# A change to a kernel

A Trainium2 kernel in raw Bass. Each change is traced through the code before it is run; then its result is given, and at the end why.

## The inputs

From the reference program:

~~~python
kernel_name = 'mk_adj_preln_d1_adj_r2_a1c786'
_drawn_inputs = setup_inputs
def setup_inputs(seed: int=0):
    np.random.seed(seed)
    _w = jnp.asarray
    def _rec_inputs():
        import jax
        import jax.numpy as jnp
        _gk = jax.random.key(seed)
        x = -0.0005207 + 1.001 * jax.random.normal(jax.random.fold_in(_gk, 1), (8, 1024, 64), jnp.float32)
        _a = jax.random.bernoulli(jax.random.fold_in(_gk, 2), 0.0078125, (8, 1024, 1024))
        adj = _a.astype(jnp.int32)
        return (x, adj)
    x, adj = _rec_inputs()
    def _L0_gnn_setup():
        import jax, jax.numpy as jnp
        import numpy as np
        B, M, D, H, NBT = (128, 128, 64, 8, 5)
        NEG_SLOPE = 0.2
        key = jax.random.key(seed)
        ks = jax.random.split(key, 10)
        s = 1.0 / np.sqrt(D)
        sp = 1.0 / np.sqrt(D * H)
        return {'atom_embeddings': jax.random.normal(ks[0], (B, M, D), dtype=jnp.float32), 'edges': jax.random.randint(ks[1], (B, M, M), 0, NBT, dtype=jnp.int32), 'Wq': jax.random.normal(ks[2], (D, D * H), dtype=jnp.float32) * s, 'bq': jnp.zeros((D * H,), dtype=jnp.float32), 'Wk': jax.random.normal(ks[3], (D, D * H), dtype=jnp.float32) * s, 'bk': jnp.zeros((D * H,), dtype=jnp.float32), 'Wv': jax.random.normal(ks[4], (D, D * H), dtype=jnp.float32) * s, 'bv': jnp.zeros((D * H,), dtype=jnp.float32), 'edge_bias': jax.random.normal(ks[5], (NBT, H), dtype=jnp.float32) * 0.1, 'Wp': jax.random.normal(ks[6], (D * H, D), dtype=jnp.float32) * sp, 'bp': jnp.zeros((D,), dtype=jnp.float32)}
    _L0_gnn_all = _L0_gnn_setup()
    _L0_gnn_in = {k: v for k, v in _L0_gnn_all.items() if k in ('Wq', 'bq', 'Wk', 'bk', 'Wv', 'bv', 'edge_bias', 'Wp', 'bp')}
    del _L0_gnn_all
    return {'x': x, 'adj': adj, 'L0_gnn_Wq': _L0_gnn_in['Wq'], 'L0_gnn_bq': _L0_gnn_in['bq'], 'L0_gnn_Wk': _L0_gnn_in['Wk'], 'L0_gnn_bk': _L0_gnn_in['bk'], 'L0_gnn_Wv': _L0_gnn_in['Wv'], 'L0_gnn_bv': _L0_gnn_in['bv'], 'L0_gnn_edge_bias': _L0_gnn_in['edge_bias'], 'L0_gnn_Wp': _L0_gnn_in['Wp'], 'L0_gnn_bp': _L0_gnn_in['bp']}
def setup_inputs(seed=0):
    import zlib
    import numpy as np
    out = dict(_drawn_inputs(seed))
    spreads = {'L0_gnn_bq': (0.0, 0.8),
     'L0_gnn_bk': (0.0, 0.8),
     'L0_gnn_bv': (0.0, 0.1),
     'L0_gnn_bp': (0.0, 0.1)}
    factors = {'L0_gnn_edge_bias': 6.929}
    for name, (base, spread) in spreads.items():
        noise = np.random.default_rng([zlib.crc32(name.encode()), seed]).standard_normal(out[name].shape)
        drawn = base * np.exp(spread * noise) if base else spread * noise
        out[name] = jnp.asarray(drawn.astype(out[name].dtype))
    for name, factor in factors.items():
        out[name] = (out[name] * factor).astype(out[name].dtype)
    return out
~~~

## The kernel

This version passes the check below. Parts that the changes do not touch are left out, as marked.

~~~python
from contextlib import ExitStack
import concourse.bass as bass
from concourse import mybir
ALU = mybir.AluOpType
ACT = mybir.ActivationFunctionType
AX_X = mybir.AxisListType.X
F32 = mybir.dt.float32
F32R = mybir.dt.float32r
BF16 = mybir.dt.bfloat16
I32 = mybir.dt.int32
P = 128
NEG = -(2.0 ** 100)
# ... lines 13 to 15 left out
def preln_graph_attention(nc, x, adj, Wq, bq, Wk, bk, Wv, bv, edge_bias, Wp, bp, out):
    B, M, D = x.shape
    H = edge_bias.shape[1]
    assert (D, H, M, B % 2) == (64, 8, 1024, 0)
    TILES = B * M // P
    TPG = M // P
    MT = TPG // 2
    BLK = MT * P
    PAIRS = H // 2
    QSCALE = 1.0 / 8.0
    GQ = 16
    GPT = P // GQ
    CAP = 32
    SLOTS = TPG * CAP
# ... lines 30 to 36 stand in the diff
    x_tiles = x.rearrange("b (t p) d -> p (b t) d", p=P)
# ... lines 38 to 40 left out
    with ExitStack() as ctx, ExitStack() as prep, ExitStack() as fast:
# ... lines 42 to 45 left out
        ident = sb("ident", [P, P])
        q_bias = sb("q_bias", [P, H])
        u_rep = sb("u_rep", [P, 2, H, GQ], F32R)
        head_const = sb("head_const", [P, H])
        out_const = sb("out_const", [P, D])
# ... lines 51 to 54 left out
        temp = sb("temp", [P, 3712], F32, prep)
# ... lines 56 to 67 left out
        beta_pick = sb("beta_pick", [P, 2, CAP, GQ], F32, fast)
# ... lines 69 to 75 left out
        adj_bf = sb("adj_bf", [P, 2, M], BF16, fast)
        adj_t = sb("adj_t", [P, 2, TPG, P], F32R, fast)
# ... lines 78 to 83 left out
        w_pair = sb("w_pair", [P, PAIRS, P], F32, fast)
        o_pairs = sb("o_pairs", [P, 2, PAIRS, P], F32, fast)
        den_rows = sb("den_rows", [P, 2, P], F32, fast)
        both_halves = sb("both_halves", [P, D], F32R, fast)
        ones_r = sb("ones_r", [P, 2], F32R, fast)
        ident_bf = sb("ident_bf", [P, P], BF16, fast)
        groups = sb("groups", [P, GPT], BF16, fast)
# ... lines 91 to 93 left out
        same_q = sb("same_q", [P, GQ], F32, fast)
        same_h = sb("same_h", [P, H], F32, fast)
        head_rows = sb("head_rows", [P, 1], F32, fast)
        zeros = sb("zeros", [P, TPG * GPT], F32, fast)
        mask_bias = sb("mask_bias", [P, 1], F32, fast)
        cnt = sb("cnt", [P, 2, TPG * GPT], F32, fast)
# ... lines 100 to 112 left out
        flag_parts = sb("flag_parts", [P, 4], F32, fast)
# ... lines 114 to 141 left out
        wq_in, wk_in, wv_in = (temp[0:D, 512 * i:512 * i + 512] for i in range(3))
# ... lines 143 to 151 stand in the diff
        row_sum, row_var, row_std, row_rstd, square_sum = (row_stats[:, i] for i in range(5))
        bank = [ctx.enter_context(nc.psum_tensor(f"bank{i}", [P, 1024 if i < 2 else 512], F32)) for i in range(6)]
        score_banks = bank[0:2]
        turn_banks = bank[2:4]
        o_bank = bank[4]
# ... lines 157 to 163 stand in the diff
        plain_ready = sem("plain_ready")
        newton_steps = sem("newton_steps")
        heads_ready = sem("heads_ready")
        x_in = [sem(f"x_in{i}") for i in range(2)]
        ident_zero = sem("ident_zero")
        ident_ready = sem("ident_ready")
        ones_ready = sem("ones_ready")
        consts_ready = sem("consts_ready")
# ... lines 172 to 175 left out
        var_ready = sem("var_ready")
        rstd_ready = sem("rstd_ready")
        squares_ready = sem("squares_ready")
        std_ready = sem("std_ready")
# ... lines 180 to 182 left out
        w_turned = sem("w_turned")
        wT_ready = sem("wT_ready")
        bias_products = sem("bias_products")
        fold_ready = sem("fold_ready")
        hi_weights = sem("hi_weights")
        folded = sem("folded")
# ... lines 189 to 203 left out
        mask_copied = sem("mask_copied")
# ... lines 205 to 210 left out
        q_lo_ready = sem("q_lo_ready")
        beta_done = sem("beta_done")
        beta_picked = sem("beta_picked")
        beta_ready = sem("beta_ready")
# ... lines 215 to 245 left out
        flag_steps = sem("flag_steps")
# ... lines 247 to 251 left out
        def every(b, s, lag, period):
            p = pair(b, s, lag)
            return p // period if p is not None and p % period == 0 else None
        def tile(b, s, lag):
            return every(b, s, lag, 4)
        def piece(b, s, lag, count, stride=1):
# ... lines 258 to 262 left out
        def q_piece(b, s, lag):
# ... lines 264 to 266 left out
                    return y, i
# ... lines 268 to 274 stand in the diff
        def tiles_of(g):
            return slice(TPG * g, TPG * g + TPG)
# ... lines 277 to 281 left out
            return h_stack[:, M * (g % 2):M * (g % 2) + M]
# ... lines 283 to 288 stand in the diff
            return (2 * p + u) % (2 * RING)
        block = ctx.enter_context(nc.Block())
        def dense_programs():
            UNITS = 2 * H * MT
            A, Y, TURN, SUM, EXP = 3, 4, 5, 5, 6
            PV, DEN_INV, O_COPY, ROWS, NORM, ADD = 15, 18, 22, 24, 25, 26
            CONST = 22
            QT = 5
            TWO_IN = 2
            BETA = 54
            K0 = 32
# ... lines 300 to 343 left out
            def every(k, lag, period):
                return (k - lag) // period if k >= lag and (k - lag) % period == 0 else None
# ... lines 346 to 617 left out
                def step(b, k):
                    if runs(b, k - EXP):
                        exp(b, k - EXP)
                    if (k + QT) % 8 == 0 and runs(b, k + QT):
                        q_hi_parts(b, k + QT)
                    i = v_batch(b, k)
                    if i is not None:
                        copy_v(b, i)
                    if runs(b, k - SUM):
                        sum_exp(b, k - SUM)
# ... lines 628 to 854 left out
        def _(pool):
# ... lines 856 to 947 left out
            with pool.If(pool.value_load(other_kinds[0:1, 0:1]) > 0):
# ... lines 949 to 961 stand in the diff
                    for c in range(PAIRS):
                        pe.matmul(fold_banks[a][0:D, (D + 1) * c:(D + 1) * c + D + 1], wqT[rows, c, :], wkT[rows, c, :],
                                  start=True, stop=True)
# ... lines 965 to 983 stand in the diff
                last.then_inc(nl_turned, 1)
# ... lines 985 to 994 left out
            def q_bank_uses(b, s):
                t = tile(b, s, RANK)
# ... lines 997 to 1006 stand in the diff
                    yield mean_ready, b + g + 1
                g = every(b, s, VEC, PPG)
# ... lines 1009 to 1014 left out
            def free(uses, b, s, i):
                past = list(uses(b, s))[:i]
                while not past and (s > 0 or b > 0):
                    b, s = (b, s - 1) if s > K0 or b == 0 else (b - 1, K0 + PPG - 1)
                    past = list(uses(b, s))
                if past:
                    pe.wait_ge(*past[-1])
# ... lines 1022 to 1046 left out
            def gather_keys(b, t, f):
                n = TPG * b + t
                pe.wait_ge(onehot_ready, 4 * n + f + 1)
# ... lines 1050 to 1070 stand in the diff
                n, t = PPG * b + p, p // 4
                if later(n):
                    pe.wait_ge(nat_copied, n)
                for u in range(2):
                    keys = t_sb[:, t % 2, p % 4 * 2 + u].rearrange("p t j -> p (t j)")
# ... lines 1076 to 1090 left out
            def turn_adj(b, t, s):
                pe.wait_ge(adj_ready, TPG * b + t + 1)
                free(adj_bank_uses, b, s, 0)
                for k in range(TPG):
# ... lines 1095 to 1105 stand in the diff
                pe.wait_ge(used_ready, TPG * b + t + 1)
                free(q_bank_uses, b, s, 0)
                pe.matmul(q_bank[:, 0:TPG * GPT], lower[:, :], used[:, t % 2, :], start=True, stop=True)\
                    .then_inc(rank_done, 1)
# ... lines 1110 to 1120 left out
            def step(b, s):
# ... lines 1122 to 1130 left out
                due = piece(b, s, TFILL, 4)
# ... lines 1132 to 1182 stand in the diff
                    for k in range(TPG):
                        last = pe.matmul(misc[:, 0:2], natural_of(b + g)[:, k, :], ones_r[:, :], start=(k == 0), stop=(k == TPG - 1))
# ... lines 1185 to 1195 left out
                for j in range(2):
                    g = coming(b, s, TURN_H + 4 * j)
                    if g is not None:
                        pe.wait_ge(nl_lo, g + 1)
                        free(q_bank_uses, b, s, i)
                        turn_rows(g, j, misc)
# ... lines 1202 to 1227 stand in the diff
            pe.wait_ge(kinds_known, 1)
# ... lines 1229 to 1231 left out
        def _(act):
            for dst, src in ((wq_in, Wq), (wk_in, Wk), (wv_in, Wv)):
                act.dma_start(dst, src).then_inc(weights_in, 16)
            for i, src in enumerate((bq, bk, bv)):
                act.dma_start(vec_rows[PAIRS * i:PAIRS * i + PAIRS, :], src.rearrange("(c p) -> c p", p=P)).then_inc(weights_in, 16)
            act.dma_start(wp_in, Wp.rearrange("(c p) d -> p c d", p=P)).then_inc(wp_landed, 16)
            def squares(g):
                act.wait_ge(centered, g + 1)
                if g >= 1:
                    act.wait_ge(square_sums, g)
                nc.scalar.activation(x_sq[:, :, :], rows_of(g), ACT.Square).then_inc(squares_ready, 1)
            def high(g):
                act.wait_ge(h_ready, g + 1)
                if g >= 2:
                    act.wait_ge(t_filled, 4 * TPG * (g - 1))
                    act.wait_ge(col_sums, g - 1)
                nc.scalar.activation(natural_of(g)[:, :, 0:D], rows_of(g), ACT.Copy).then_inc(nl_hi, 1)
            def copy_turned(g, j, src):
                act.wait_ge(nl_turned, 2 * g + j + 1)
                if g >= 2 and j == 0:
                    act.wait_ge(q_filled, 16 * (g - 1))
# ... lines 1253 to 1270 stand in the diff
                for a in range(2):
                    parts = fold_banks[a][0:D, 0:260].rearrange("p (c d) -> p c d", d=D + 1)
                    for rows in both:
                        nc.scalar.activation(g_hi[rows].rearrange("p (c a) z d -> p a c z d", a=2)[:, a],
                                             parts[:, :, 0:D].unsqueeze(2).to_broadcast([D, PAIRS, 2, D]),
                                             ACT.Copy, scale=QSCALE).then_inc(hi_weights, 1)
# ... lines 1277 to 1288 stand in the diff
                if later(n, 2):
# ... lines 1290 to 1302 stand in the diff
                act.wait_ge(t_filled, 4 * n + f + 1)
# ... lines 1304 to 1323 left out
            def copy_natural(b, p):
# ... lines 1325 to 1328 left out
                nc.scalar.activation(nat_sb[:, t % 2, 2 * i:2 * i + 2, :, 0:D].rearrange("p u k d -> p (u k) d"),
                                     nat_bank[:, 0:256].rearrange("p (i d) -> p i d", d=D), ACT.Copy).then_inc(nat_copied, 1)
            def high_q(b, y, c):
                for a in range(2):
                    head, n = 2 * c + a, 4 * b + y
                    if a == 0:
                        act.wait_ge(q_filled, 4 * n + c + 1)
# ... lines 1336 to 1342 stand in the diff
                if p is not None:
# ... lines 1344 to 1347 left out
                due = piece(b, s, TFILL, 4)
# ... lines 1349 to 1361 stand in the diff
                    high_q(b, *due)
# ... lines 1363 to 1377 left out
                g = every(b, s, VEC, PPG)
# ... lines 1379 to 1392 stand in the diff
            act.wait_ge(kinds_known, 1)
# ... lines 1394 to 1396 left out
        def _(dve):
            def center(g):
                dve.wait_ge(x_in[g % 2], 16 * (g // 2 + 1))
                nc.vector.tensor_reduce(row_sum[:, tiles_of(g)], rows_of(g), AX_X, ALU.add).then_inc(sums_ready, 1)
                dve.wait_ge(sums_ready, g + 1)
                nc.vector.scalar_tensor_tensor(rows_of(g), row_sum[:, tiles_of(g)].unsqueeze(2).to_broadcast([P, TPG, D]),
                                               -1.0 / D, rows_of(g), ALU.mult, ALU.add).then_inc(centered, 1)
            def variance(g):
                dve.wait_ge(squares_ready, g + 1)
                nc.vector.tensor_reduce(square_sum[:, tiles_of(g)], x_sq[:, :, :], AX_X, ALU.add).then_inc(square_sums, 1)
                dve.wait_ge(square_sums, g + 1)
                nc.vector.tensor_scalar(row_var[:, tiles_of(g)], square_sum[:, tiles_of(g)], 1.0 / D, EPS, ALU.mult, ALU.add)\
                    .then_inc(var_ready, 1)
            def normed(g):
                dve.wait_ge(rstd_ready, g + 1)
                nc.vector.scalar_tensor_tensor(rows_of(g), rows_of(g), 0.0,
                                               row_rstd[:, tiles_of(g)].unsqueeze(2).to_broadcast([P, TPG, D]),
                                               ALU.max, ALU.mult).then_inc(h_ready, 1)
            def low(g):
                part = natural_of(g)
                dve.wait_ge(nl_hi, g + 1)
# ... lines 1418 to 1448 stand in the diff
                            g_hi_part, g_lo_part = (part[rows].rearrange("p (c a) z d -> p a z c d", a=2)[:, a, z]
                                                    for part in (g_hi, g_lo))
                            nc.vector.scalar_tensor_tensor(g_lo_part, parts[:, :, 0:D], QSCALE, g_hi_part.bitcast(F32),
                                                           ALU.mult, ALU.subtract)
# ... lines 1453 to 1480 stand in the diff
                dve.wait_ge(cnt_ready, n + 1)
                if later(n, 2):
                    dve.wait_ge(rank_done, n - 1)
                nc.vector.tensor_scalar(used[:, t % 2, :], cnt[:, t % 2, :], 1.0, None, ALU.min).then_inc(used_ready, 1)
            def take_ranks(b, t):
                n = TPG * b + t
                dve.wait_ge(rank_done, n + 1)
                if later(n, 2):
                    dve.wait_ge(onehot_ready, 4 * n - 4)
                dve.nop(nofuse=True)
                nc.vector.tensor_tensor_reduce(val[:, t % 2, :], q_bank[:, 0:TPG * GPT], used[:, t % 2, :], 1.0, 0.0,
                                               ALU.mult, ALU.max, val_max[:, t % TPG:t % TPG + 1]).then_inc(val_ready, 1)
            def low_q(b, y, c):
                for a in range(2):
# ... lines 1495 to 1508 stand in the diff
                nc.vector.tensor_reduce(beta[:, bass.ds(2 * PPG * b + 2 * PPG * g + CAP * half, CAP)],
                                        beta_pick[:, half], AX_X, ALU.add).then_inc(beta_ready, 1)
            def take_scores(b, p, u):
                n, t, i = PPG * b + p, p // 4, slot(p, u)
                if u == 0:
                    if p % 4 == 0:
                        dve.wait_ge(mask_in[t % 2], 16 * H * (MT * b + t // 2 + 1))
# ... lines 1516 to 1533 left out
            def step(b, s):
                p = pair(b, s, Y)
                if p is not None:
                    for u in range(2):
                        i = slot(p, u)
                        dve.wait_ge(a_ready, 2 * PPG * b + 2 * p + u + 1)
# ... lines 1540 to 1553 stand in the diff
                        cols = square_sums_adj[:, bass.ds(TPG * b + t - TPG + 1, TPG)]
# ... lines 1555 to 1558 left out
                due = q_piece(b, s, QFILL + 1)
# ... lines 1560 to 1579 stand in the diff
                    nc.vector.scalar_tensor_tensor(shift[:, cols], wmax[:, cols], -1.0, shift_neg[:, cols],
                                                   ALU.mult, ALU.min).then_inc(shift_ready, 1)
# ... lines 1582 to 1627 left out
            def flags(s):
                if s == K0 + 12:
                    dve.wait_ge(vals_noted, B)
# ... lines 1631 to 1653 stand in the diff
                            last = nc.vector.tensor_reduce(w_sum[rows, a, :], w_pair[heads, :, D * a:D * a + D]
# ... lines 1655 to 1680 left out
~~~

## The check

Each version is built for the chip and then run in the instruction-level simulator with its race detector on. The run must end, and the outputs must be finite and agree with the reference within bounds. A version can fail by a data race, a semaphore race, a deadlock, NaN or inf, wrong values, a read of memory that it has not written, or a refusal by the build. The simulator fills memory that was never written with NaN and refuses most reads of bytes that still belong to an earlier tile.

## Change 1, to the kernel above

~~~diff
--- before.py
+++ after.py
@@ -30,7 +30,7 @@
     PPG = 4 * TPG
     RING = 8
     LOAD, CONV, COUNT, TURN_A, USED, RANK, VAL, ONEHOT = 0, 4, 6, 5, 7, 8, 9, 9
-    MASK, MASK_OUT, MASK_IN, TFILL, QFILL, BETA, COLSUM, VEC = 10, 14, 15, 13, 9, 10, 18, 26
+    MASK, MASK_OUT, MASK_IN, TFILL, QFILL, BETA, COLSUM, VEC = 10, 14, 15, 13, 9, 14, 18, 26
     SCORE, A_LINE, Y, TURN, PV, X_ADD, MOVE_O, PROJ, NORM, SUM, OUT = 17, 19, 20, 21, 22, 24, 26, 31, 32, 34, 35
     K0 = 32
     X_LOAD, CENTER, SQUARES, VARIANCE, RSTD, NORMED, HIGH, LOW, TURN_H, STORE_H = 8, 19, 20, 21, 23, 29, 30, 31, 34, 39
@@ -143,9 +143,10 @@
         wp_in = temp[:, 1536:1792].rearrange("p (c d) -> p c d", c=PAIRS)
         wqT, wvT = (temp[:, 2048 + 256 * i:2304 + 256 * i].rearrange("p (c d) -> p c d", c=PAIRS) for i in range(2))
         wkT = temp[:, 3328:3588].rearrange("p (c d) -> p c d", c=PAIRS)
-        bq_col, bk_col, bv_col, bqk = (temp[:, 2816 + 4 * i:2820 + 4 * i] for i in range(4))
+        bq_col, bk_col, bv_col = (temp[:, 2816 + 4 * i:2820 + 4 * i] for i in range(3))
+        bqk = temp[:, 2904:2912]
         bp_row = temp[0:1, 2832:2896]
-        eb_row = temp[0:1, 2896:2904].rearrange("p (c a) -> p a c", a=2)
+        eb_row = temp[0:1, 2896:2904]
         ones = temp[:, 2944:3072]
         wp_bv = temp[:, 3072:3328].rearrange("p (c d) -> p c d", c=PAIRS)
         vec_rows = temp[0:3 * PAIRS, 1792:1920]
@@ -157,7 +158,7 @@
         misc = bank[5]
         halves4 = [score_banks[i // 2][:, 512 * (i % 2):512 * (i % 2) + 512] for i in range(4)]
         row_bank, turned_bank, t_bank, m_bank = halves4
-        fold_banks, value_banks = (row_bank, turned_bank), (turn_banks[1], turn_banks[0])
+        fold_banks, value_banks = (row_bank, turned_bank), (turned_bank, turn_banks[0])
         o_part, nat_bank, adj_bank, q_bank = turn_banks[0][:, 0:256], turn_banks[1], o_bank, misc
         weights_in = sem("weights_in")
         wp_landed = sem("wp_landed")
@@ -268,7 +269,7 @@
             return None
         def beta_piece(b, s, lag):
             for half in range(2):
-                g = every(b, s, lag + 4 * half, PPG)
+                g = every(b, s, lag + 8 * half, PPG)
                 if g is not None:
                     return g, half
             return None
@@ -283,6 +284,12 @@
         def coming(b, s, lag):
             g = every(b, s, lag, PPG)
             return b + g + 1 if g is not None and b + g + 1 < B else None
+        def first(b, t):
+            return b == 0 and t == 0
+        def q_dst(b, y, c):
+            return row_bank if b == 0 and y == 0 and c % 2 else misc
+        def beta_dst(g, half):
+            return turned_bank if g == 0 and half == 0 else misc
         def later(count, least=1):
             return not isinstance(count, int) or count >= least
         def slot(p, u):
@@ -949,13 +956,6 @@
                 dense_gpsimd(pool)
         @block.tensor
         def _(pe):
-            pe.wait_ge(weights_in, 16 * 6)
-            pe.wait_ge(ident_ready, 1)
-            for src, dst, c0 in ((wq_in, turn_banks[0], 0), (wk_in, turn_banks[0], 256), (wv_in, turn_banks[1], 0)):
-                for c in range(PAIRS):
-                    pe.transpose(dst[:, c0 + D * c:c0 + D * c + D], src[:, P * c:P * c + P], ident[0:D, 0:D])
-            pe.transpose(turn_banks[1][:, 256:268], vec_rows, ident[0:12, 0:12]).then_inc(w_turned, 1)
-            pe.wait_ge(wT_ready, 4)
             both = slice(0, D), slice(D, P)
             def fold_scores():
                 for a, rows in enumerate(both):
@@ -965,19 +965,22 @@
                         last = pe.matmul(fold_banks[a][0:D, 264 + c:265 + c], wkT[rows, c, 0:D], bq_col[rows, c:c + 1],
                                          start=True, stop=True)
                 last.then_inc(fold_ready, 1)
-            def fold_values():
+            def fold_constants():
                 pe.wait_ge(wp_landed, 16 * 3)
-                pe.wait_ge(ones_ready, 1)
-                pe.wait_ge(bias_products, PAIRS)
-                for a, rows in enumerate(both):
-                    for c in range(PAIRS):
-                        pe.matmul(value_banks[a][0:D, D * c:D * c + D], wvT[rows, c, :], wp_in[rows, c, :], start=True, stop=True)
-                    sums = value_banks[a][:, 328:332]
-                    pe.matmul(sums, ones[rows, :], bqk[rows, :], start=True, stop=False)
-                    pe.matmul(sums, ones[0:1, :], eb_row[:, a, :], start=False, stop=True)
+                pe.wait_ge(bias_products, 2)
+                sums = turn_banks[1][:, 0:H]
+                pe.matmul(sums, ones, bqk[:, :], start=True, stop=False)
+                pe.matmul(sums, ones[0:1, :], eb_row, start=False, stop=True).then_inc(fold_ready, 1)
+            def fold_values(a):
+                rows = both[a]
                 for c in range(PAIRS):
-                    pe.matmul(value_banks[0][:, 256:256 + D], ones, wp_bv[:, c, :], start=(c == 0), stop=False)
-                pe.matmul(value_banks[0][:, 256:256 + D], ones[0:1, :], bp_row, start=False, stop=True).then_inc(fold_ready, 1)
+                    last = pe.matmul(value_banks[a][0:D, D * c:D * c + D], wvT[rows, c, :], wp_in[rows, c, :], start=True, stop=True)
+                last.then_inc(fold_ready, 1)
+            def fold_output():
+                pe.wait_ge(bias_products, 2 + PAIRS)
+                for c in range(PAIRS):
+                    pe.matmul(value_banks[1][:, 256:256 + D], ones, wp_bv[:, c, :], start=(c == 0), stop=False)
+                pe.matmul(value_banks[1][:, 256:256 + D], ones[0:1, :], bp_row, start=False, stop=True).then_inc(fold_ready, 1)
             def turn_rows(g, j, dst):
                 for i in range(MT):
                     last = pe.transpose(dst[:, P * i:P * i + P], natural_of(g)[:, MT * j + i, :].bitcast(F32), ident[:, :])
@@ -997,10 +1000,10 @@
                 if t is not None:
                     yield val_ready, TPG * b + t + 1
                 due = beta_piece(b, s, BETA)
-                if due is not None:
+                if due is not None and beta_dst(b + due[0], due[1]) is misc:
                     yield beta_picked, 2 * (b + due[0]) + due[1] + 1
                 due = q_piece(b, s, QFILL)
-                if due is not None:
+                if due is not None and q_dst(b, *due) is misc:
                     yield q_lo_ready, 8 * (4 * b + due[0]) + 2 * due[1] + 2
                 g = every(b, s, COLSUM, PPG)
                 if g is not None:
@@ -1050,21 +1053,25 @@
                 g = b + t // TPG
                 if t % TPG == 0 and f == 0:
                     pe.wait_ge(nl_lo, g + 1)
-                if later(n) or f:
+                if first(b, t) and f == 0:
+                    pe.wait_ge(mask_copied, 4)
+                elif later(n) or f:
                     pe.wait_ge(t_copied, 4 * n + f)
                 for i in range(2):
                     last = pe.matmul(t_bank[:, 256 * i:256 * i + 256], natural_of(g)[:, 2 * f + i, :],
                                      onehot[:, t % 2, 2 * f + i].rearrange("p g j -> p (g j)"), start=True, stop=True)
                 last.then_inc(t_filled, 1)
-            def gather_masks(b, t, f):
+            def gather_masks(b, t, f, dst=m_bank):
                 n = TPG * b + t
                 pe.wait_ge(onehot_ready, 4 * n + f + 1)
                 if f == 0:
                     pe.wait_ge(adj_copied, n + 1)
-                if later(n) or f:
+                if first(b, t) and f > 1:
+                    pe.wait_ge(mask_copied, f - 1)
+                elif later(n):
                     pe.wait_ge(mask_copied, 4 * n + f)
                 for i in range(2):
-                    last = pe.matmul(m_bank[:, 256 * i:256 * i + 256], adj_t[:, t % 2, 2 * f + i, :],
+                    last = pe.matmul(dst[:, 256 * i:256 * i + 256], adj_t[:, t % 2, 2 * f + i, :],
                                      onehot[:, t % 2, 2 * f + i].rearrange("p g j -> p (g j)"), start=True, stop=True)
                 last.then_inc(mask_filled, 1)
             def natural(b, p):
@@ -1095,11 +1102,11 @@
                     last = pe.transpose(adj_bank[:, :].bitcast(BF16)[:, P * k:P * k + P], adj_bf[:, t % 2, P * k:P * k + P],
                                         ident_bf[:, :])
                 last.then_inc(a_turned, 1)
-            def count(b, t, s):
+            def count(b, t, s, dst=adj_bank):
                 pe.wait_ge(adj_ready, TPG * b + t + 1)
                 free(adj_bank_uses, b, s, 0)
                 for k in range(TPG):
-                    last = pe.matmul(adj_bank[:, GPT * k:GPT * k + GPT], adj_bf[:, t % 2, P * k:P * k + P], groups[:, :],
+                    last = pe.matmul(dst[:, GPT * k:GPT * k + GPT], adj_bf[:, t % 2, P * k:P * k + P], groups[:, :],
                                      start=True, stop=True)
                 last.then_inc(cnt_done, 1)
             def rank(b, t, s):
@@ -1132,51 +1139,57 @@
                 if due is not None:
                     gather_keys(b, *due)
                 due = piece(b, s, MASK, 4)
-                if due is not None:
+                if due is not None and not first(b, due[0]):
                     gather_masks(b, *due)
                 p = pair(b, s, SCORE)
                 if p is not None:
                     natural(b, p)
                 t = tile(b, s, TURN_A)
-                if t is not None:
+                if t is not None and not first(b, t):
                     turn_adj(b, t, s)
                 t = tile(b, s, COUNT)
-                if t is not None:
+                if t is not None and not first(b, t):
                     count(b, t, s)
                 due = piece(b, s, PROJ, 2)
                 if due is not None:
                     project(b, *due, s)
                 i = 0
                 t = tile(b, s, RANK)
-                if t is not None:
+                if t is not None and not first(b, t):
                     rank(b, t, s)
                     i += 1
                 due = beta_piece(b, s, BETA)
                 if due is not None:
                     g, half = due
                     pe.wait_ge(stack_copied, 2 * (b + g) + 2)
-                    free(q_bank_uses, b, s, i)
+                    dst = beta_dst(b + g, half)
+                    if dst is misc:
+                        free(q_bank_uses, b, s, i)
+                        i += 1
                     keys = h_stack[:, bass.ds(M * ((b + g) % 2) + BLK * half, BLK)]
                     for k in range(2):
-                        last = pe.matmul(misc[:, :], u_rep[:, k].rearrange("p h q -> p (h q)"), keys,
+                        last = pe.matmul(dst[:, :], u_rep[:, k].rearrange("p h q -> p (h q)"), keys,
                                          start=(k == 0), stop=(k == 1))
                     last.then_inc(beta_done, 1)
-                    i += 1
                 due = q_piece(b, s, QFILL)
                 if due is not None:
                     y, c = due
                     g = b + y // 4
                     if y % 4 == 0 and c == 0:
                         pe.wait_ge(stack_copied, 2 * g + 2)
-                    free(q_bank_uses, b, s, i)
+                    dst = q_dst(b, y, c)
+                    if dst is misc:
+                        free(q_bank_uses, b, s, i)
+                        i += 1
+                    elif c == 3:
+                        pe.wait_ge(q_lo_ready, 4)
                     keys = h_stack[:, bass.ds(M * (g % 2) + 256 * (y % 4), 256)]
                     for a in range(2):
                         for k, part in enumerate((g_hi, g_lo)):
-                            last = pe.matmul(misc[:, 256 * a:256 * a + 256],
+                            last = pe.matmul(dst[:, 256 * a:256 * a + 256],
                                              part[:, 2 * c + a].rearrange("p z d -> p (z d)"), keys,
                                              start=(k == 0), stop=(k == 1))
                     last.then_inc(q_filled, 1)
-                    i += 1
                 g = every(b, s, COLSUM, PPG)
                 if g is not None:
                     free(q_bank_uses, b, s, i)
@@ -1202,26 +1215,44 @@
                         i += 1
                 if isinstance(b, int) and b == B - 1 and s == K0 + 16:
                     free(q_bank_uses, b, s, i)
-                    pe.wait_ge(flag_steps, 7)
+                    pe.wait_ge(flag_steps, 6)
                     pe.transpose(misc[0:1, 0:P], flag_col[:, :], ident[:, :]).then_inc(flag_turned, 1)
+            pe.wait_ge(ident_ready, 1)
+            pe.wait_ge(plain_ready, 1)
+            pe.wait_ge(consts_ready, 7)
+            count(0, 0, 0, row_bank)
+            turn_adj(0, 0, 0)
+            rank(0, 0, 0)
+            pe.wait_ge(weights_in, 16 * 6)
+            for src, dst, c0 in ((wq_in, turn_banks[0], 0), (wk_in, turn_banks[0], 256), (wv_in, turn_banks[1], 0)):
+                for c in range(PAIRS):
+                    pe.transpose(dst[:, c0 + D * c:c0 + D * c + D], src[:, P * c:P * c + P], ident[0:D, 0:D])
+            pe.transpose(turn_banks[1][:, 256:268], vec_rows, ident[0:12, 0:12]).then_inc(w_turned, 1)
+            for j in range(2):
+                gather_masks(0, 0, j, (m_bank, t_bank)[j])
+            pe.wait_ge(wT_ready, 4)
             fold_scores()
-            pe.wait_ge(plain_ready, 1)
-            for s in range(COUNT + 1):
-                step(0, s)
+            for j in range(2):
+                gather_masks(0, 0, 2 + j, (m_bank, t_bank)[j])
+            fold_constants()
             pe.wait_ge(nl_lo, 1)
             for j in range(2):
-                turn_rows(0, j, (t_bank, m_bank)[j])
-            pe.wait_ge(consts_ready, 7)
-            for s in range(COUNT + 1, QFILL):
-                step(0, s)
-            fold_values()
+                turn_rows(0, j, (misc, turn_banks[0])[j])
             pe.wait_ge(folded, 6)
             pe.wait_ge(stack_copied, 2)
-            for s in range(QFILL, K0):
+            for s in range(K0):
                 if s == SCORE:
+                    pe.wait_ge(heads_ready, 1)
+                if s == TURN:
+                    pe.wait_ge(hi_weights, 9)
+                if s == PV:
+                    pe.wait_ge(hi_weights, 10)
                     pe.wait_ge(folded, 8)
-                    pe.wait_ge(hi_weights, 10)
                 step(0, s)
+                if s in (SCORE, SCORE + 2):
+                    fold_values((s - SCORE) // 2)
+                if s == SCORE + 1:
+                    fold_output()
             for b in range(B):
                 for s in range(K0, K0 + PPG):
                     step(b, s)
@@ -1253,18 +1284,6 @@
                     act.wait_ge(beta_done, 2 * (g - 1))
                     act.wait_ge(stack_stored[g % 2], 16 * (g // 2))
                 nc.scalar.activation(stack_of(g)[:, BLK * j:BLK * j + BLK], src, ACT.Copy).then_inc(stack_copied, 1)
-            squares(0)
-            act.wait_ge(var_ready, 1)
-            nc.scalar.activation(row_std[:, tiles_of(0)], row_var[:, tiles_of(0)], ACT.Sqrt).then_inc(std_ready, 1)
-            act.wait_ge(w_turned, 1)
-            for dst, src in ((wqT, turn_banks[0][:, 0:256]), (wkT[:, :, 0:D], turn_banks[0][:, 256:512]),
-                             (wvT, turn_banks[1][:, 0:256])):
-                nc.scalar.activation(dst, src.rearrange("p (c d) -> p c d", d=D), ACT.Copy)
-            nc.scalar.activation(wkT[:, :, D], turn_banks[1][:, 260:264], ACT.Copy)
-            nc.scalar.activation(temp[:, 2816:2828], turn_banks[1][:, 256:268], ACT.Copy).then_inc(wT_ready, 4)
-            high(0)
-            act.wait_ge(consts_ready, 7)
-            nc.scalar.activation(flag_parts[:, 2:3], zeros[:, 0:1], ACT.Exp)
             both = slice(0, D), slice(D, P)
             def high_weights():
                 act.wait_ge(fold_ready, 1)
@@ -1277,12 +1296,11 @@
                         nc.scalar.activation(u_rep[rows, 0].rearrange("p (c a) q -> p a c q", a=2)[:, a],
                                              parts[:, :, D:D + 1].to_broadcast([D, PAIRS, GQ]),
                                              ACT.Copy, scale=QSCALE).then_inc(hi_weights, 1)
-            def value_weights():
-                act.wait_ge(fold_ready, 2)
-                for a in range(2):
-                    nc.scalar.activation(w_pair[both[a], :, D * a:D * a + D],
-                                         value_banks[a][0:D, 0:256].rearrange("p (c d) -> p c d", d=D), ACT.Copy)\
-                        .then_inc(hi_weights, 1)
+            def value_weights(a):
+                act.wait_ge(fold_ready, 3 + 2 * a)
+                nc.scalar.activation(w_pair[both[a], :, D * a:D * a + D],
+                                     value_banks[a][0:D, 0:256].rearrange("p (c d) -> p c d", d=D), ACT.Copy)\
+                    .then_inc(hi_weights, 1)
             def copy_adj(b, t):
                 n = TPG * b + t
                 act.wait_ge(a_turned, n + 1)
@@ -1290,13 +1308,13 @@
                     act.wait_ge(mask_filled, 4 * n - 4)
                 nc.scalar.activation(adj_t[:, t % 2].rearrange("p t m -> p (t m)"), adj_bank[:, :].bitcast(BF16), ACT.Square,
                                      accum_out=square_sums_adj[:, bass.ds(n, 1)]).then_inc(adj_copied, 1)
-            def copy_masks(b, t, f):
+            def copy_masks(b, t, f, src=m_bank):
                 n = TPG * b + t
                 act.wait_ge(mask_filled, 4 * n + f + 1)
                 if f == 0 and later(n, 2):
                     act.wait_ge(mask_stored[t % 2], 16 * (MT * b + t // 2))
                 nc.scalar.activation(mask_own[:, t % 2].rearrange("p g t j -> p t g j")[:, 2 * f:2 * f + 2],
-                                     m_bank[:, :].rearrange("p (t g j) -> p t g j", t=2, g=GPT),
+                                     src[:, :].rearrange("p (t g j) -> p t g j", t=2, g=GPT),
                                      ACT.Identity, bias=mask_bias[:, :], scale=-NEG).then_inc(mask_copied, 1)
             def copy_keys(b, t, f):
                 n = TPG * b + t
@@ -1336,7 +1354,7 @@
                         if c == 0 and later(n, 2):
                             act.wait_ge(scores_ready, 8 * n - 8)
                     nc.scalar.activation(q_hi[:, y % 2, :, GQ * head:GQ * head + GQ],
-                                         misc[:, 256 * a:256 * a + 256].rearrange("p (g q) -> p g q", q=GQ),
+                                         q_dst(b, y, c)[:, 256 * a:256 * a + 256].rearrange("p (g q) -> p g q", q=GQ),
                                          ACT.Identity, bias=q_bias[:, head:head + 1]).then_inc(q_hi_ready, 1)
             def step(b, s):
                 p = pair(b, s, TURN)
@@ -1349,13 +1367,13 @@
                 if due is not None:
                     copy_keys(b, *due)
                 due = piece(b, s, MASK, 4)
-                if due is not None:
+                if due is not None and not first(b, due[0]):
                     copy_masks(b, *due)
                 p = pair(b, s, SCORE)
                 if p is not None:
                     copy_natural(b, p)
                 t = tile(b, s, TURN_A)
-                if t is not None:
+                if t is not None and not first(b, t):
                     copy_adj(b, t)
                 due = q_piece(b, s, QFILL)
                 if due is not None:
@@ -1379,14 +1397,30 @@
                 if g is not None:
                     act.wait_ge(vec_done, b + g + 1)
                     nc.scalar.activation(vecs[:, bass.ds(D * (b + g), D)], misc[:, 0:D], ACT.Copy).then_inc(vec_ready, 1)
+            squares(0)
+            act.wait_ge(var_ready, 1)
+            nc.scalar.activation(row_std[:, tiles_of(0)], row_var[:, tiles_of(0)], ACT.Sqrt).then_inc(std_ready, 1)
+            copy_adj(0, 0)
+            act.wait_ge(w_turned, 1)
+            for dst, src in ((wqT, turn_banks[0][:, 0:256]), (wkT[:, :, 0:D], turn_banks[0][:, 256:512]),
+                             (wvT, turn_banks[1][:, 0:256])):
+                nc.scalar.activation(dst, src.rearrange("p (c d) -> p c d", d=D), ACT.Copy)
+            nc.scalar.activation(wkT[:, :, D], turn_banks[1][:, 260:264], ACT.Copy)
+            nc.scalar.activation(temp[:, 2816:2828], turn_banks[1][:, 256:268], ACT.Copy).then_inc(wT_ready, 4)
+            for j in range(2):
+                copy_masks(0, 0, j, (m_bank, t_bank)[j])
+            high(0)
+            act.wait_ge(consts_ready, 7)
+            nc.scalar.activation(flag_parts[:, 2:3], zeros[:, 0:1], ACT.Exp)
             high_weights()
-            for s in range(COUNT + 1):
+            for j in range(2):
+                copy_masks(0, 0, 2 + j, (m_bank, t_bank)[j])
+            for j in range(2):
+                copy_turned(0, j, (misc, turn_banks[0])[j][:, :])
+            for s in range(K0):
                 step(0, s)
-            for j in range(2):
-                copy_turned(0, j, (t_bank, m_bank)[j][:, :])
-            value_weights()
-            for s in range(COUNT + 1, K0):
-                step(0, s)
+                if s in (SCORE + 1, SCORE + 3):
+                    value_weights((s - SCORE - 1) // 2)
             for b in range(B):
                 for s in range(K0, K0 + PPG):
                     step(b, s)
@@ -1418,31 +1452,9 @@
                 nc.vector.tensor_tensor(part[:, :, D:P], rows_of(g), part[:, :, 0:D].bitcast(F32), ALU.subtract)\
                     .then_inc(nl_lo, 1)
             both = slice(0, D), slice(D, P)
-            center(0)
-            dve.wait_ge(ident_ready, 1)
-            nc.vector.tensor_reduce(same_q[:, :], ident[:, :].rearrange("p (h q) -> p q h", q=GQ), AX_X, ALU.add)
-            nc.vector.tensor_reduce(same_h[:, :], ident[:, :].rearrange("p (h q) -> p h q", q=GQ), AX_X, ALU.add)\
-                .then_inc(flag_steps, 1)
-            nc.vector.tensor_copy(ident_bf[:, :], ident[:, :])
-            nc.vector.tensor_tensor(both_halves[:, :], ident[:, 0:D], ident[:, D:P], ALU.add)
-            nc.vector.tensor_scalar(ones_r[:, :], ident[:, 0:2], 0.0, 1.0, ALU.mult, ALU.add)
-            dve.wait_ge(flag_steps, 1)
-            nc.vector.tensor_copy(groups[:, :], same_h[:, :]).then_inc(plain_ready, 1)
-            variance(0)
-            dve.wait_ge(std_ready, 1)
-            nc.vector.reciprocal(row_rstd[:, tiles_of(0)], row_std[:, tiles_of(0)]).then_inc(rstd_ready, 1)
-            normed(0)
-            low(0)
-            dve.wait_ge(wT_ready, 4)
-            dve.wait_ge(wp_landed, 16 * 3)
-            nc.vector.scalar_tensor_tensor(bqk, bq_col, QSCALE, bk_col, ALU.mult, ALU.mult)
-            for c in range(PAIRS):
-                nc.vector.tensor_scalar(wp_bv[:, c, :], wp_in[:, c, :], bv_col[:, c:c + 1], None, ALU.mult)\
-                    .then_inc(bias_products, 1)
-            dve.wait_ge(consts_ready, 7)
             def low_weights():
-                dve.wait_ge(hi_weights, 8)
                 for a in range(2):
+                    dve.wait_ge(hi_weights, 4 * a + 4)
                     parts = fold_banks[a][0:D, 0:260].rearrange("p (c d) -> p c d", d=D + 1)
                     for rows in both:
                         for z in range(2):
@@ -1453,28 +1465,22 @@
                         u_hi, u_lo = (u_rep[rows, k].rearrange("p (c a) q -> p a c q", a=2)[:, a] for k in range(2))
                         nc.vector.scalar_tensor_tensor(u_lo, parts[:, :, D:D + 1].to_broadcast([D, PAIRS, GQ]),
                                                        QSCALE, u_hi.bitcast(F32), ALU.mult, ALU.subtract).then_inc(folded, 1)
-                for a in range(2):
                     for rows in both:
                         last = nc.vector.tensor_scalar(q_bias[rows, :].rearrange("p (c a) -> p a c", a=2)[:, a],
                                                        fold_banks[a][0:D, 264:268], QSCALE, None, ALU.mult)
                     last.then_inc(folded, 1)
             def constants():
                 dve.wait_ge(fold_ready, 2)
-                dve.wait_ge(hi_weights, 10)
-                for a in range(2):
-                    nc.vector.tensor_copy(head_const[:, :].rearrange("p (c a) -> p a c", a=2)[:, a],
-                                          value_banks[a][:, 328:332]).then_inc(flag_steps, 1)
-                nc.vector.tensor_copy(out_const[:, :], value_banks[0][:, 256:256 + D]).then_inc(folded, 2)
-                dve.wait_ge(flag_steps, 3)
-                nc.vector.tensor_tensor(same_h[:, :], same_h[:, :], head_const[:, :], ALU.mult).then_inc(heads_ready, 1)
+                nc.vector.tensor_tensor(same_h[:, :], same_h[:, :], turn_banks[1][:, 0:H], ALU.mult).then_inc(heads_ready, 1)
+                nc.vector.tensor_copy(head_const[:, :], turn_banks[1][:, 0:H])
                 dve.wait_ge(heads_ready, 1)
                 nc.vector.tensor_reduce(head_rows[:, :], same_h[:, :], AX_X, ALU.add).then_inc(consts_done, 1)
                 dve.wait_ge(consts_done, 1)
-            def take_counts(b, t):
+            def take_counts(b, t, src=adj_bank):
                 n = TPG * b + t
                 dve.wait_ge(cnt_done, n + 1)
                 dve.nop(nofuse=True)
-                nc.vector.tensor_tensor_reduce(cnt[:, t % 2, :], adj_bank[:, 0:TPG * GPT], zeros[:, :], 1.0, 0.0,
+                nc.vector.tensor_tensor_reduce(cnt[:, t % 2, :], src[:, 0:TPG * GPT], zeros[:, :], 1.0, 0.0,
                                                ALU.add, ALU.add, cnt_sums[:, t % TPG:t % TPG + 1]).then_inc(cnt_ready, 1)
             def flag_used(b, t):
                 n = TPG * b + t
@@ -1495,14 +1501,14 @@
                     head, n = 2 * c + a, 4 * b + y
                     dve.wait_ge(q_hi_ready, 8 * n + 2 * c + 2)
                     nc.vector.scalar_tensor_tensor(q_lo[:, y % 2, :, GQ * head:GQ * head + GQ],
-                                                   misc[:, 256 * a:256 * a + 256].rearrange("p (g q) -> p g q", q=GQ),
+                                                   q_dst(b, y, c)[:, 256 * a:256 * a + 256].rearrange("p (g q) -> p g q", q=GQ),
                                                    q_bias[:, head:head + 1],
                                                    q_hi[:, y % 2, :, GQ * head:GQ * head + GQ].bitcast(F32),
                                                    ALU.add, ALU.subtract).then_inc(q_lo_ready, 1)
             def pick_beta(b, g, half):
                 n = b + g
                 dve.wait_ge(beta_done, 2 * n + half + 1)
-                nc.vector.scalar_tensor_tensor(beta_pick[:, half], misc[:, :].rearrange("p (g q) -> p g q", q=GQ),
+                nc.vector.scalar_tensor_tensor(beta_pick[:, half], beta_dst(n, half)[:, :].rearrange("p (g q) -> p g q", q=GQ),
                                                head_rows[:, :], same_q[:, :].unsqueeze(1).to_broadcast([P, CAP, GQ]),
                                                ALU.add, ALU.mult).then_inc(beta_picked, 1)
                 dve.wait_ge(beta_picked, 2 * n + half + 1)
@@ -1540,14 +1546,14 @@
                         nc.vector.scalar_tensor_tensor(w[:, i, :], w[:, i, :], shift[:, i:i + 1], a_line[:, i % 2, :],
                                                        ALU.add, ALU.max).then_inc(y_ready, 1)
                 t = tile(b, s, COUNT + 1)
-                if t is not None:
+                if t is not None and not first(b, t):
                     take_counts(b, t)
                 p = pair(b, s, SCORE)
                 if p is not None:
                     for u in range(2):
                         take_scores(b, p, u)
                 t = tile(b, s, USED)
-                if t is not None:
+                if t is not None and not first(b, t):
                     flag_used(b, t)
                     if t % TPG == TPG - 1:
                         dve.wait_ge(adj_copied, TPG * b + t + 1)
@@ -1560,20 +1566,20 @@
                 if due is not None:
                     low_q(b, *due)
                 t = tile(b, s, VAL)
-                if t is not None:
+                if t is not None and not first(b, t):
                     take_ranks(b, t)
                 four = p is not None and p % 2 == 1
                 if four:
                     n = PPG // 2 * b + p // 2
                     cols = slice(slot(p - 1, 0), slot(p - 1, 0) + 4)
                     beta_four = beta[:, bass.ds(2 * PPG * b + 2 * p - 2, 4)]
-                    if p % PPG == 1:
-                        dve.wait_ge(beta_ready, 2 * (b + p // PPG) + 2)
+                    if p % (PPG // 2) == 1:
+                        dve.wait_ge(beta_ready, 2 * b + p // (PPG // 2) + 1)
                     dve.wait_ge(scores_taken, 2 * (PPG * b + p) + 2)
                     nc.vector.scalar_tensor_tensor(shift_neg[:, cols], wmax[:, cols], -5.0, beta_four,
                                                    ALU.mult, ALU.subtract).then_inc(neg_ready, 1)
                 due = piece(b, s, ONEHOT, 4)
-                if due is not None:
+                if due is not None and not first(b, due[0]):
                     mark(b, *due)
                 if four:
                     dve.wait_ge(neg_ready, n + 1)
@@ -1631,23 +1637,59 @@
                     nc.vector.tensor_scalar(val_top[:, :], val_top[:, :], -float(CAP), None, ALU.add).then_inc(flag_steps, 1)
                 if s == K0 + 13:
                     dve.wait_ge(kinds_noted, B)
-                    dve.wait_ge(flag_steps, 4)
+                    dve.wait_ge(flag_steps, 3)
                     nc.vector.tensor_reduce(flag_parts[:, 0:1], square_sums_adj[:, :], AX_X, ALU.max).then_inc(flag_steps, 1)
                     nc.vector.tensor_reduce(flag_parts[:, 1:2], val_top[:, :], AX_X, ALU.max).then_inc(flag_steps, 1)
                 if s == K0 + 14:
-                    dve.wait_ge(flag_steps, 6)
+                    dve.wait_ge(flag_steps, 5)
                     nc.vector.tensor_reduce(flag_col[:, :], flag_parts[:, 0:2], AX_X, ALU.max).then_inc(flag_steps, 1)
                 if s == K0 + 17:
                     dve.wait_ge(flag_turned, 1)
                     nc.vector.tensor_reduce(flag_top[:, :], misc[0:1, 0:P], AX_X, ALU.max).then_inc(flag_steps, 1)
-                    dve.wait_ge(flag_steps, 8)
+                    dve.wait_ge(flag_steps, 7)
                     nc.vector.tensor_scalar(other_kinds[:, :], flag_top[:, :], 0.0, None, ALU.is_gt).then_inc(kinds_known, 1)
+            dve.wait_ge(ident_ready, 1)
+            nc.vector.tensor_reduce(same_h[:, :], ident[:, :].rearrange("p (h q) -> p h q", q=GQ), AX_X, ALU.add)\
+                .then_inc(flag_steps, 1)
+            nc.vector.tensor_copy(ident_bf[:, :], ident[:, :])
+            dve.wait_ge(flag_steps, 1)
+            nc.vector.tensor_copy(groups[:, :], same_h[:, :]).then_inc(plain_ready, 1)
+            nc.vector.tensor_reduce(same_q[:, :], ident[:, :].rearrange("p (h q) -> p q h", q=GQ), AX_X, ALU.add)
+            nc.vector.tensor_tensor(both_halves[:, :], ident[:, 0:D], ident[:, D:P], ALU.add)
+            nc.vector.tensor_scalar(ones_r[:, :], ident[:, 0:2], 0.0, 1.0, ALU.mult, ALU.add)
+            nc.vector.tensor_scalar(bqk[:, :], ident[:, 0:H], 0.0, None, ALU.mult).then_inc(flag_steps, 1)
+            center(0)
+            variance(0)
+            dve.wait_ge(consts_ready, 7)
+            take_counts(0, 0, row_bank)
+            flag_used(0, 0)
+            dve.wait_ge(std_ready, 1)
+            nc.vector.reciprocal(row_rstd[:, tiles_of(0)], row_std[:, tiles_of(0)]).then_inc(rstd_ready, 1)
+            take_ranks(0, 0)
+            mark(0, 0, 0)
+            mark(0, 0, 1)
+            normed(0)
+            mark(0, 0, 2)
+            dve.wait_ge(wT_ready, 4)
+            dve.wait_ge(flag_steps, 2)
+            for a in range(2):
+                nc.vector.scalar_tensor_tensor(bqk[both[a], :].rearrange("p (c a) -> p a c", a=2)[:, a], bq_col[both[a], :], QSCALE,
+                                               bk_col[both[a], :], ALU.mult, ALU.mult).then_inc(bias_products, 1)
+            mark(0, 0, 3)
+            low(0)
+            low_weights()
+            constants()
+            dve.wait_ge(wp_landed, 16 * 3)
             for s in range(K0):
-                if s == QFILL - 1:
-                    low_weights()
                 step(0, s)
-                if s == QFILL:
-                    constants()
+                if QFILL + 1 <= s <= QFILL + PAIRS:
+                    c = s - QFILL - 1
+                    nc.vector.tensor_scalar(wp_bv[:, c, :], wp_in[:, c, :], bv_col[:, c:c + 1], None, ALU.mult)\
+                        .then_inc(bias_products, 1)
+                if s == SCORE + 3:
+                    dve.wait_ge(fold_ready, 5)
+                    dve.wait_ge(hi_weights, 10)
+                    nc.vector.tensor_copy(out_const[:, :], value_banks[1][:, 256:256 + D]).then_inc(folded, 2)
                 if s == VEC - 3:
                     for a, heads in enumerate(both):
                         for rows in both:
~~~

### Trace

1. The diff in order.
- Line 30: BETA goes from 10 to 14.
- 143: `bqk` moves to temp 2904:2912, 8 wide; `eb_row` becomes flat.
- 157: `value_banks` becomes (turned_bank, turn_banks[0]).
- 268: the beta halves are 8 apart.
- 283: `first`, `q_dst`, `beta_dst` are new; the odd q pieces of y=0 and the first beta piece use row_bank and turned_bank.
- 949–1006: weight transposes move; the fold splits into `fold_constants`, `fold_values(a)`, `fold_output`.
- 1050–1182: turn_adj, count, rank and gather_masks of tile 0 of graph 0 leave `step`; count and gather_masks take a `dst`.
- 1202: new PE prologue. 1253–1392: new ACT prologue, `value_weights(a)`.
- 1418–1653: new DVE prologue, `constants`, a beta wait per half, flag_steps one lower.

2. temp columns. bq/bk/bv hold 2816:2828, bp_row 2832:2896, eb_row 2896:2904, bqk 2904:2912, ones from 2944: no overlap. DVE first zeroes all of bqk (`flag_steps` reaches 2), waits for 2, then writes rows 0:64 at columns 2c and rows 64:128 at 2c+1. So `ones` against bqk sums each head over its own rows, in head order 2c+a, which is the order head_const had. The load of eb_row is left out.

3. Are `ones` ready for `fold_constants` with the ones_ready wait gone? PE now holds `consts_ready, 7`, as it did before the old fold. The writers of both lie in left-out lines, so no fault can be shown there.

4. Prologue deadlock walk.
- PE: count(0) into row_bank, turn_adj, rank (needs used_ready 1), weight transposes, masks 0 and 1 (onehot 1, 2), wT_ready 4, fold_scores, masks 2 and 3, fold_constants, nl_lo.
- DVE: center, variance (squares from ACT), take_counts, flag_used, std_ready, take_ranks, mark 0, mark 1, normed, mark 2, wT_ready, bqk, mark 3, low, low_weights, constants.
- ACT: squares, std, copy_adj, w_turned, wT copies, masks 0 and 1, high(0), high_weights, masks 2 and 3, copy_turned.
- ACT's masks 0 and 1 need marks 0 and 1, which precede DVE's wT_ready wait. high(0) needs normed, before mark 2. low needs high(0). high_weights needs fold_ready 1, which PE gives after wT_ready. No cycle among the printed waits.

5. Does ACT read mask_bias before its own consts_ready wait? copy_masks(0,0,0) waits for mask_filled 1, and PE gave that after its own `consts_ready, 7`; the order is carried through PE.

6. Bank reuse in the prologue. row_bank is read by take_counts, and PE's rank waits for used_ready 1, which follows cnt_ready, so fold_scores writes later. misc is read by take_ranks, and turn_rows follows nl_lo 1, later on DVE. turn_banks are read by ACT's copies, and wT_ready 4 stands before fold_constants and turn_rows. Masks f=2 and f=3 wait mask_copied 1 and 2, the reads of m_bank and t_bank. Keys f=0 wait mask_copied 4.

7. Does cnt_ready 1 still free adj_bank for tile 1, with count(0) now in row_bank? copy_adj(0,0) reads that bank. `pe.wait_ge(adj_copied, n + 1)` in gather_masks(0,0,0) is earlier on PE, so that read is over.

8. low_weights: per a, ACT gives hi_weights four times, so the waits 4 and 8 match. folded gets 2 + 1 per a, 6 in all, which PE awaits before its steps; out_const makes 8.

9. constants: `heads_ready` is raised before head_const is copied from turn_banks[1]. Can natural at s=17 overwrite that bank under the copy? PE has by then waited for q_lo_ready 4 at c=3, raised by a DVE instruction after the copy. The Trainium skill calls the Vector queue strict FIFO, and waiting DVE instructions lie between. Closed.

10. q pieces of y=0. c=0 and c=2 use misc through `free`; c=1 goes to row_bank after folded 6; c=3 waits q_lo_ready 4, which is 2 for c=0 plus 2 for c=1. low_q waits for both ACT halves, so the engines do not share the bank. The index i counts only misc uses, as q_bank_uses now yields only those. At s=9 `free` finds val_ready 1 from s=8; stack_copied 2 covers misc's other reader.

11. Beta half 0 of graph 0 goes to turned_bank at s=14, and fold_values(0) writes that bank after step 17. What keeps pick_beta's read before it? At s=17 PE runs gather_masks(0,1,3), whose wait is onehot_ready 8; mark(0,1,3) is DVE step 9+4+3=16. pick_beta's call is unprinted; a lag of BETA+1 puts it in step 15, before. c=3 in row_bank is read by then too, as low_q comes ahead of mark within a step.

12. beta_ready: p=1 (s=18) waits 1; p=17 (s=34) waits 2, with half 1 issued at s=22. For p=33 (s=50) the wait is 2b+3, and that half is issued at s=46. Columns 2p−2 for p=17 are 32:36, half 1. Consistent.

13. fold_ready: scores 1, constants 2, values(0) 3 at s=17, output 4 at s=18, values(1) 5 at s=19. value_weights waits 3 and 5. bias_products 2+4 are raised at DVE steps 10 to 13. out_const waits fold_ready 5 and hi_weights 10, so ACT's and DVE's reads of turn_banks[0] are apart. values(1) has start=True after output finished; only bits clear, data stays.

14. Later use: PE waits hi_weights 9 before TURN (21), hi_weights 10 and folded 8 before PV (22). DVE's wait at step 20 needs ACT step 20 and PE step 19, neither of which needs DVE step 21. w_sum at 23 follows hi_weights 10.

15. flag_steps: 1, 2, then 3 at K0+12, 5, 6, 7; the waits 3, 5, 6, 7 agree. both_halves and ones_r now follow plain_ready, but PE's nl_lo wait is later on DVE than both.

16. Nothing printed fails. The riskiest new access is fold_values(0) overwriting turned_bank after pick_beta, closed by `pe.wait_ge(onehot_ready, 4 * n + f + 1)`. The remaining doubt is the left-out writers of ones and eb_row. The forecast is a pass.

Verdict before the run: it passes the check (chance of passing: 72 in 100).

### Result

The version passed the check. It also gave the right result on a Trainium2 chip.

## Why change 1 passed

A near version failed with a data race:

~~~text
PsumBankConflict: PSUM bank conflict (core 0): Activation READ(bank2) and the earlier PE WRITE(bank2) both use PSUM bank 4, partitions 0-31, and nothing orders them: the earlier instruction is PE instruction #210 and engine Activation is only synchronized with PE instructions through #206.
Prior Instruction I-6054 :  PE Matmult out=[dt.float32@bank2_set+256:[[512, 128], [1, 64]]] in=[dt.float32@temp_set+3264:[[3712, 128], [1, 64]], dt.float32@temp_set+2944:[[3712, 128], [1, 128]]] start_tensor_calc=False stop_tensor_calc=False tile_size=(128, 128) tile_position=(0, 0) 
[cut]
~~~

From that version to this one:

~~~diff
--- before.py
+++ after.py
@@ -1250,7 +1250,7 @@
                     pe.wait_ge(folded, 8)
                 step(0, s)
-                if s in (SCORE, SCORE + 1):
-                    fold_values(s - SCORE)
-                if s == SCORE + 2:
+                if s in (SCORE, SCORE + 2):
+                    fold_values((s - SCORE) // 2)
+                if s == SCORE + 1:
                     fold_output()
             for b in range(B):
@@ -1298,5 +1298,5 @@
                                              ACT.Copy, scale=QSCALE).then_inc(hi_weights, 1)
             def value_weights(a):
-                act.wait_ge(fold_ready, 3 + a)
+                act.wait_ge(fold_ready, 3 + 2 * a)
                 nc.scalar.activation(w_pair[both[a], :, D * a:D * a + D],
                                      value_banks[a][0:D, 0:256].rearrange("p (c d) -> p c d", d=D), ACT.Copy)\
@@ -1420,6 +1420,6 @@
             for s in range(K0):
                 step(0, s)
-                if s in (SCORE + 1, SCORE + 2):
-                    value_weights(s - SCORE - 1)
+                if s in (SCORE + 1, SCORE + 3):
+                    value_weights((s - SCORE - 1) // 2)
             for b in range(B):
                 for s in range(K0, K0 + PPG):
~~~

`value_banks[1]` is `turn_banks[0]`, the tensor `bank2`. Three accesses to it matter here: `fold_values(1)` writes columns 0 to 255, `fold_output` writes columns 256 to 319, and ACT's `value_weights(1)` reads the former. The Trainium skill's PSUM page gives the rule: two engines must not use one bank and quadrant together, even at disjoint columns.

In the near version PE ran values(0), values(1), output, raising `fold_ready` to 3, 4, 5. ACT waited `3 + a`, so 4 for a=1, and read bank2 with nothing ordering that read against the output matmuls, which PE issues after the raise to 4. The message names that pair. PE #210 writes `bank2_set+256` from temp 3264, which is `wp_bv` at c=3 (3072+192), and from `ones` at 2944. ACT was ordered only through #206.

This version puts the output between the two value folds. `fold_values(1)` is PE's last writer of this fold, raising 5, and ACT waits `3 + 2 * a`, again 5. PE completes matmuls in program order, so that wait covers the output's too. `dve.wait_ge(hi_weights, 10)` then keeps DVE's `out_const` read behind ACT's read, and PE waits `hi_weights, 10` and `folded, 8` at `s == PV` before that step; no later use of `o_part` is printed. The start flag of values(1) clears bits, not the output's data.

The trace in hindsight. The forecast was right. Step 13 decided it: it counted `fold_ready` as 3, 4, 5 and matched the waits 3 and 5, though it did not spell out that the 5 keeps ACT off bank2 until the output is written. Step 16 named another place as riskiest, turned_bank.

Step 13 is false in "bias_products 2+4 are raised at DVE steps 10 to 13": the first two are raised in DVE's prologue, with `bqk`, and only the other four in those steps. `fold_constants` waits for the first two in PE's prologue, so this matters, but the waits still agree.

Step 14 is incomplete in "needs ACT step 20 and PE step 19": ACT's step 20 runs `copy_keys` for t=1, f=3, which waits `t_filled` 8, raised in PE's step 20. No cycle follows.

Step 3 left the writers of `ones` open, and step 11 guessed pick_beta's lag because its call is not printed. The pass shows no fault from either in the runs; it does not confirm the lag itself.

To carry over. When folds are split so that two products share one PSUM bank, check that each reader's semaphore count covers the last write to that bank, not just the write of its own columns, or that the later write waits for that read.
